# Ordering of the Pool residual subtractions in the three-way bf16 split of Q and K, across the four batches

A Trainium2 kernel in raw Bass, reviewed for correctness before it was run.

## The reference

~~~python
import numpy as np
import jax
import jax.numpy as jnp
def _softmax(x, axis=-1):
    return jax.nn.softmax(x, axis=axis)
def _gelu(x):
    return jax.nn.gelu(x, approximate=True)
def _silu(x):
    return jax.nn.silu(x)
def _sigmoid(x):
    return jax.nn.sigmoid(x)
def _layernorm(x, axis=-1, eps=1e-05):
    m = jnp.mean(x, axis=axis, keepdims=True)
    v = jnp.var(x, axis=axis, keepdims=True)
    return (x - m) / jnp.sqrt(v + eps)
def _scatter_add(tgt, idx, src, axis=0):
    return tgt.at[idx].add(src)
def _segment_sum(src, seg, n):
    return jax.ops.segment_sum(src, seg, n)
kernel_name = 'mk_prb_d1_jaxref_r8_367c42'
def setup_inputs(seed: int=0):
    np.random.seed(seed)
    _w = jnp.asarray
    def _L0_attn_setup():
        import jax, jax.numpy as jnp
        import numpy as np
        EMBED_DIM = 128
        NUM_HEADS = 16
        D_K = EMBED_DIM // NUM_HEADS
        B, T = (4, 256)
        key = jax.random.key(seed)
        k_x, k_wqkv, k_wo = jax.random.split(key, 3)
        x = jax.random.normal(k_x, (B, T, EMBED_DIM), dtype=jnp.float32)
        std = np.sqrt(2.0 / EMBED_DIM).astype(np.float32)
        W_qkv = jax.random.normal(k_wqkv, (EMBED_DIM, 3 * EMBED_DIM), dtype=jnp.float32) * std
        b_qkv = jnp.zeros((3 * EMBED_DIM,), dtype=jnp.float32)
        W_o = jax.random.normal(k_wo, (EMBED_DIM, EMBED_DIM), dtype=jnp.float32) * std
        b_o = jnp.zeros((EMBED_DIM,), dtype=jnp.float32)
        return {'x': x, 'W_qkv': W_qkv, 'b_qkv': b_qkv, 'W_o': W_o, 'b_o': b_o}
    _L0_attn_in = _L0_attn_setup()
    def _L0_ffn_setup():
        import jax, jax.numpy as jnp
        import numpy as np
        B, S, D, F, E, K = (2, 256, 128, 256, 8, 2)
        key = jax.random.key(seed)
        ks = jax.random.split(key, 5)
        scale = 0.02
        return {'x': jax.random.normal(ks[0], (B, S, D), dtype=jnp.float32), 'Wg': jax.random.normal(ks[1], (E, D), dtype=jnp.float32) * scale, 'W1': jax.random.normal(ks[2], (E, F, D), dtype=jnp.float32) * scale, 'W2': jax.random.normal(ks[3], (E, F, D), dtype=jnp.float32) * scale, 'W3': jax.random.normal(ks[4], (E, D, F), dtype=jnp.float32) * scale}
    _L0_ffn_in = _L0_ffn_setup()
    _d = {'L0_attn_x': _L0_attn_in['x'], 'L0_attn_W_qkv': _L0_attn_in['W_qkv'], 'L0_attn_b_qkv': _L0_attn_in['b_qkv'], 'L0_attn_W_o': _L0_attn_in['W_o'], 'L0_attn_b_o': _L0_attn_in['b_o'], 'L0_ffn_Wg': _L0_ffn_in['Wg'], 'L0_ffn_W1': _L0_ffn_in['W1'], 'L0_ffn_W2': _L0_ffn_in['W2'], 'L0_ffn_W3': _L0_ffn_in['W3']}
    _x0 = _d['L0_attn_x']
    _d['L0_attn_x'] = jax.random.normal(jax.random.fold_in(jax.random.key(seed), 1), (4, 512, 128), dtype=_x0.dtype)
    del _x0
    return _d
def reference(L0_attn_x, L0_attn_W_qkv, L0_attn_b_qkv, L0_attn_W_o, L0_attn_b_o, L0_ffn_Wg, L0_ffn_W1, L0_ffn_W2, L0_ffn_W3):
    def _L0_attn_ref(x, W_qkv, b_qkv, W_o, b_o):
        import jax, jax.numpy as jnp
        import numpy as np
        EMBED_DIM = 128
        NUM_HEADS = 16
        D_K = EMBED_DIM // NUM_HEADS
        B, T = (4, 256)
        Bsz, Tlen, D = x.shape
        qkv = x @ W_qkv + b_qkv
        q, k, v = jnp.split(qkv, 3, axis=-1)
        def heads(t):
            return t.reshape(Bsz, Tlen, NUM_HEADS, D_K).transpose(0, 2, 1, 3)
        q, k, v = (heads(q), heads(k), heads(v))
        scores = jnp.einsum('bhqd,bhkd->bhqk', q, k) / jnp.sqrt(jnp.float32(D_K))
        causal = jnp.tril(jnp.ones((Tlen, Tlen), dtype=bool))
        scores = jnp.where(causal[None, None], scores, -jnp.inf)
        attn = jax.nn.softmax(scores, axis=-1)
        out = jnp.einsum('bhqk,bhkd->bhqd', attn, v)
        out = out.transpose(0, 2, 1, 3).reshape(Bsz, Tlen, D)
        return out @ W_o + b_o
    def _L0_ffn_ref(x, Wg, W1, W2, W3):
        import jax, jax.numpy as jnp
        import numpy as np
        B, S, D, F, E, K = (2, 256, 128, 256, 8, 2)
        k = K
        scores = jnp.einsum('bsd,ed->bse', x, Wg)
        topk_scores, topk_idx = jax.lax.top_k(scores, k)
        topk_probs = jax.nn.softmax(topk_scores, axis=-1)
        h1 = jnp.einsum('bsd,efd->bsef', x, W1)
        h2 = jnp.einsum('bsd,efd->bsef', x, W2)
        hidden = jax.nn.silu(h1) * h2
        expert_out = jnp.einsum('bsef,edf->bsed', hidden, W3)
        onehot = jax.nn.one_hot(topk_idx, scores.shape[-1], dtype=x.dtype)
        gating = jnp.einsum('bsk,bske->bse', topk_probs, onehot)
        return jnp.einsum('bse,bsed->bsd', gating, expert_out)
    x = L0_attn_x
    xn = _layernorm(x, axis=-1)
    x = x + _L0_attn_ref(xn, L0_attn_W_qkv, L0_attn_b_qkv, L0_attn_W_o, L0_attn_b_o) + _L0_ffn_ref(xn, L0_ffn_Wg, L0_ffn_W1, L0_ffn_W2, L0_ffn_W3)
    return x
_drawn_inputs = setup_inputs
def setup_inputs(seed=0):
    import zlib
    import numpy as np
    out = dict(_drawn_inputs(seed))
    spreads = {'L0_attn_b_qkv': (0.0, 0.1), 'L0_attn_b_o': (0.0, 0.345)}
    factors = {'L0_ffn_Wg': 8.0, 'L0_ffn_W1': 8.0, 'L0_ffn_W2': 8.0, 'L0_ffn_W3': 8.0}
    for name, (base, spread) in spreads.items():
        noise = np.random.default_rng([zlib.crc32(name.encode()), seed]).standard_normal(out[name].shape)
        drawn = base * np.exp(spread * noise) if base else spread * noise
        out[name] = jnp.asarray(drawn.astype(out[name].dtype))
    for name, factor in factors.items():
        out[name] = (out[name] * factor).astype(out[name].dtype)
    return out
~~~

## The kernel before

This version failed with a data race:

~~~text
RaceCondition: Single-core race (core 0)
WRITE(early) without proper synchronization with prior op READ(early) which is Pool instruction #43, but this WRITE is only synchronized with Pool instructions through #42.
Prior Instruction I-607 :  PL TensorTensor wait:S[parts_done]>=4 out=[dt.bfloat16@parts_set+4096:[[6144, 128], [1536, 2], [1, 512]]] in=[dt.float32@early_set+2048:[[3072, 128], [1, 1024]], dt.bfloat16@parts_set+3584:[[6144, 128], [1536, 2], [1, 512]]] op=AluOpType.subtract  update:S[rest_done]++1
Current Instruction I-609 :  PL TensorTensor wait:S[parts_done]>=5 out=[dt.float32@early_set+2048:[[3072, 128], [1, 1024]]] in=[dt.float32@early_set:[[3072, 128], [1, 1024]], dt.bfloat16@parts_set:[[6144, 128], [1536, 2], [1, 512]]] op=AluOpType.subtract  update:S[rest_done]++1
~~~

~~~python
from contextlib import ExitStack
import concourse.bass as bass
from concourse import mybir
ALU = mybir.AluOpType
ACT = mybir.ActivationFunctionType
AX = mybir.AxisListType
F32 = mybir.dt.float32
BF16 = mybir.dt.bfloat16
I32 = mybir.dt.int32
U32 = mybir.dt.uint32
P = 128
HEADS = 16
DK = 8
QUAD = 4
EXPERTS = 8
TOP = 2
EPS = 1e-5
MASKED = -3.0e38
Q_PART = (0, 0, 0, 1, 1, 2)
K_PART = (0, 1, 2, 0, 1, 0)
TERM_ROWS = len(Q_PART) * DK
SHIFT_ROW = 64
SHIFT_PARTS = 3
VW = 16
ROWS = 96
CHUNKS = (((0, 0, 0),), ((1, 0, 0),), ((0, 1, 0), (0, 3, 384)), ((1, 1, 0), (1, 3, 384)), ((0, 2, 0), (1, 2, 256)))
DIAGONALS = ((0, 512, 5), (1408, 512, 2), (2304, 512, 1))
MAX_GROUPS = tuple((3, c, 1) for c in range(4)) + tuple((2, c, 1) for c in range(4)) + ((1, 0, 2), (1, 2, 2), (0, 0, 4))
NMAX = len(MAX_GROUPS)
NEXP = 2 * len(CHUNKS)
def chunk_of(c, j):
    for n, parts in enumerate(CHUNKS):
        for head, tile, col in parts:
            if (head, tile) == (c % 2, j):
                return 5 * (c // 2) + n, col
def attention_and_experts(nc, x, w_qkv, b_qkv, bqk_t, w_o, b_o, wg_t, w12_t, w3_t, out):
    B, T, D = x.shape
    F = w12_t.shape[2] // 2
    TILES = T // P
    NT = B * TILES
    QUADS = HEADS // QUAD
    STEPS = B * QUADS
    FC = F // P
    SLOTS = NT * P * TOP
    NBLK = SLOTS // P + EXPERTS - 1
    SCALE = float(DK) ** -0.5
    assert D == P and T == 512 and HEADS * DK == D and FC == 2
    with ExitStack() as ctx:
        def sb(name, shape, dt=F32):
            return ctx.enter_context(nc.sbuf_tensor(name, shape, dt))
        def bank(name):
            return ctx.enter_context(nc.psum_tensor(name, [P, 512], F32))
        def sem(name):
            return ctx.enter_context(nc.semaphore(name))
        qk_dram = nc.dram_tensor("qk_parts_dram", [B, P, 2, 3, T], BF16).ap()
        xs_dram = nc.dram_tensor("sorted_x_dram", [NBLK * P, D], F32).ap()
        ys_dram = nc.dram_tensor("sorted_y_dram", [NBLK * P, D], F32).ap()
        OTS = QUADS + 1
        wqkv = sb("wqkv", [P, 3 * D])
        wvg = sb("wvg", [P, D + EXPERTS])
        wo = sb("wo", [P, D])
        w12 = sb("w12", [P, EXPERTS, 2 * F])
        w3 = sb("w3", [P, EXPERTS, FC, D])
        bq = sb("bq", [P, 2])
        bv_row = sb("bv_row", [P, D])
        bo_row = sb("bo_row", [P, D])
        ident = sb("ident", [P, P])
        ident_bf = sb("ident_bf", [P, P], BF16)
        ones_bf = sb("ones_bf", [P, P], BF16)
        before = sb("before", [P, P], BF16)
        future = sb("future", [P, P], BF16)
        iota_e = sb("iota_e", [P, EXPERTS])
        iota_128 = sb("iota_128", [P, NT])
        iota_blk = sb("iota_blk", [P, NBLK])
        tri_e = sb("tri_e", [P, EXPERTS, EXPERTS])
        zeros = sb("zeros", [P, 1024])
        xt = sb("xt", [P, NT, D])
        xn = sb("xn", [P, NT, D])
        xa = sb("xa", [P, NT, D])
        xnT = sb("xnT", [P, B, T])
        stats = sb("stats", [P, NT, 6])
        mv = sb("mv", [P, NT, 2])
        ve = sb("ve", [P, NT])
        sd = sb("sd", [P, NT])
        rstd = sb("rstd", [P, NT])
        nmr = sb("nmr", [P, NT])
        early = sb("early", [P, 6 * T])
        qkf = early[:, 0:4 * T].rearrange("p (n w t) -> p n w t", n=2, w=2)
        rest = early[:, 4 * T:6 * T].rearrange("p (w t) -> p w t", w=2)
        parts = sb("parts", [P, 2, 2, 3, T], BF16)
        qx = sb("qx", [P, QUADS, QUAD, T], BF16)
        kx = sb("kx", [P, QUADS, QUAD, T], BF16)
        v = sb("v", [P, B, TILES, HEADS, VW])
        nmax = sb("nmax", [P, 2, QUAD, TILES])
        nmr_rows = sb("nmr_rows", [TILES * QUAD, 2, P])
        nm_rest = sb("nm_rest", [TILES * QUAD, 2, P])
        nm_parts = sb("nm_parts", [TILES * QUAD, 2, 3, P], BF16)
        probs = sb("probs", [P, 2, NEXP * 512])
        ot = sb("ot", [P, OTS, T])
        rden = sb("rden", [P, HEADS])
        on = sb("on", [P, TILES, D])
        onT = sb("onT", [P, TILES * P])
        sc = sb("sc", [P, NT, EXPERTS])
        mx = sb("mx", [P, NT, 8])
        ix = sb("ix", [P, NT, 8], U32)
        ixf = sb("ixf", [P, NT, TOP])
        onehot = sb("onehot", [P, NT * TOP, EXPERTS], BF16)
        dsc = sb("dsc", [P, NT])
        esc = sb("esc", [P, NT])
        prob = sb("prob", [P, TOP, NT])
        cnt = sb("cnt", [P, EXPERTS], BF16)
        total = sb("total", [P, EXPERTS])
        over = sb("over", [P, EXPERTS, NT])
        nblk = sb("nblk", [P, EXPERTS])
        first = sb("first", [P, EXPERTS])
        last = sb("last", [P, EXPERTS])
        first128 = sb("first128", [P, EXPERTS])
        tri_t = sb("tri_t", [P, EXPERTS, EXPERTS])
        rank = sb("rank", [P, NT * TOP, EXPERTS])
        posf = sb("posf", [P, NT * TOP])
        pos = sb("pos", [P, NT * TOP], U32)
        past = sb("past", [P, NBLK, EXPERTS])
        ebf = sb("ebf", [P, NBLK])
        eb = sb("eb", [P, NBLK], I32)
        NXS = 4
        xs = sb("xs", [P, NXS, D])
        fx = early[:, 0:3 * 512].rearrange("p (n f) -> p n f", n=3)
        th = sb("th", [P, F])
        hid = sb("hid", [P, 2, F])
        yg = early[:, 3 * 512:3 * 512 + 4 * TOP * D].rearrange("p (n c d) -> p n c d", n=4, c=TOP)
        acc = early[:, 5 * 512:6 * 512].rearrange("p (n d) -> p n d", n=4)
        SM = [bank(f"SM{i}") for i in range(2)]
        ST = [bank(f"ST{i}") for i in range(2)]
        PO = bank("PO")
        M = bank("M")
        FH = bank("FH")
        FM = bank("FM")
        s_x = [sem(f"x_in{b}") for b in range(B)]
        s_w = sem("w_in")
        s_wf = sem("ffn_w_in")
        s_const = sem("const_done")
        s_pc = sem("pool_chain")
        s_zero = sem("zeros_done")
        s_wvg = sem("wvg_done")
        s_dc = sem("dve_chain")
        s_ve = sem("var_done")
        s_sd = sem("sd_done")
        s_rstd = sem("rstd_done")
        s_xn = sem("xn_done")
        s_xa = sem("xa_done")
        s_m = sem("misc_written")
        s_mf = sem("misc_read")
        s_part = sem("parts_done")
        s_rest = sem("rest_done")
        s_bounce = sem("parts_in_dram")
        s_slot = [sem(f"qkx_in{g}") for g in range(QUADS)]
        s_shift = [sem(f"shift_in{g}") for g in range(QUADS)]
        s_kxz = sem("qkx_cleared")
        s_v = sem("v_done")
        s_v1 = sem("v_ones_done")
        s_sm = sem("scores_written")
        s_max = sem("max_done")
        s_nm = sem("negmax_parts")
        s_st = sem("scoresT_written")
        s_exp = sem("exp_done")
        s_sel = sem("causal_done")
        s_po = sem("pv_written")
        s_poz = sem("pv_cleared")
        s_ot = sem("pv_read")
        s_oh = sem("onehot_done")
        s_ds = sem("score_gap_done")
        s_es = sem("score_gap_exp")
        s_rank = sem("rank_written")
        s_pos = sem("pos_done")
        s_eb = sem("block_expert_done")
        s_xz = sem("sorted_x_cleared")
        s_xs_out = sem("sorted_x_out")
        s_xs = [sem(f"block_in{i}") for i in range(NXS)]
        s_f1 = sem("ffn_mid_written")
        s_fx = sem("ffn_mid_read")
        s_fh = sem("h_written")
        s_th = sem("tanh_done")
        s_hid = sem("hidden_done")
        s_ys = [sem(f"y_out{i}") for i in range(3)]
        s_yg = [sem(f"y_in{i}") for i in range(4)]
        s_res = sem("result_done")
        s_out = sem("out_written")
        UNITS = NBLK + 3
        FIRST_FFN = 4
        beside = {(s, k): [] for s in range(-1, STEPS + 2) for k in range(NMAX)}
        for b in range(1, B):
            beside[(0, 3 * b - 3)].append(("xnT", b))
            beside[(0, 3 * b - 2)].append(("q", b))
            beside[(0, 3 * b - 2)].append(("k", b))
            beside[(0, 3 * b - 1)].append(("v", b, 0))
            beside[(0, 3 * b)].append(("v", b, 1))
        beside[(1, 1)].append(("route",))
        for s in range(STEPS):
            beside[(s, 10)].append(("shift", s + 1))
            beside[(s, 4)].append(("pv", s - 1))
        beside[(STEPS, 0)].append(("pv", STEPS - 1))
        for b in range(B):
            s = QUADS * b + QUADS + 1
            for i in range(TILES):
                beside[(s, 1 + 2 * i if s < STEPS + 1 else 0)].append(("otT", b, i))
            beside[(s, 9 if s < STEPS + 1 else 1)].append(("onT", b))
            beside[(s, 10 if s < STEPS + 1 else 2)].append(("wo", b))
        spots = [(s, k) for s in range(FIRST_FFN, STEPS) for k in (0, 3, 6, 9)]
        for u in range(UNITS):
            beside[spots[u] if u < len(spots) else (STEPS, 3)].append(("ffn", u))
        order = [("xnT", 0), ("q", 0), ("k", 0), ("v", 0, 0), ("v", 0, 1), ("max", 0), ("shift", 0)]
        for s in range(0, STEPS + 2):
            for k in range(NMAX):
                if s + 1 < STEPS:
                    order.append(("max1", s + 1, k))
                if s < STEPS and k < NEXP:
                    order.append(("exp1", s, k))
                order += [w for w in beside[(s, k)] if not (w[0] == "shift" and w[1] >= STEPS) and not (w[0] == "pv" and w[1] < 0)]
        flat = []
        for w in order:
            flat += [("max1", w[1], k) for k in range(NMAX)] if w[0] == "max" else [w]
        order = flat
        MISC = ("xnT", "q", "k", "v", "shift", "otT", "onT", "wo")
        turn = {w: n for n, w in enumerate([w for w in order if w[0] in MISC])}
        def in_order(table):
            for w in order:
                if w[0] in table:
                    table[w[0]](*w[1:])
        x_v = x.rearrange("b (t p) d -> p b t d", p=P)
        out_v = out.rearrange("b (t p) d -> p (b t) d", p=P)
        block = ctx.enter_context(nc.Block())
        @block.sync
        def _(sp):
            for b in range(B):
                sp.dma_start(xt[:, TILES * b:TILES * (b + 1), :], x_v[:, b]).then_inc(s_x[b], 16)
            sp.dma_start(w12[:, :, :], w12_t).then_inc(s_wf, 16)
            sp.dma_start(w3[:, :, :, :], w3_t).then_inc(s_wf, 16)
            sp.wait_ge(s_zero, 1)
            for n in range(0, NBLK, 8):
                m = min(8, NBLK - n)
                sp.dma_start(xs_dram[n * P:(n + m) * P, :].rearrange("(p r) d -> p (r d)", p=P),
                             zeros[:, 0:m * D]).then_inc(s_xz, 16)
            def bounce(b):
                sp.wait_ge(s_rest, 2 * b + 2)
                sp.dma_start(qk_dram[b], parts[:, b % 2]).then_inc(s_bounce, 16)
            def quad_in(s):
                b, g = s // QUADS, s % QUADS
                if s >= QUADS:
                    sp.wait_ge(s_st, NEXP * (s - QUADS + 1))
                if g == 0:
                    sp.wait_ge(s_bounce, 16 * (b + 1))
                if s == 0:
                    sp.wait_ge(s_kxz, 2)
                if s >= QUADS:
                    sp.dma_start(qx[SHIFT_ROW:SHIFT_ROW + SHIFT_PARTS, g].rearrange("p c t -> p (c t)"),
                                 zeros[0:SHIFT_PARTS, :].bitcast(BF16)).then_inc(s_slot[g], 16)
                src = qk_dram[b].rearrange("(h d) w a t -> w a d h t", d=DK)
                hs = slice(QUAD * g, QUAD * (g + 1))
                for n in range(len(Q_PART)):
                    rows = slice(DK * n, DK * (n + 1))
                    sp.dma_start(qx[rows, g], src[0, Q_PART[n], :, hs]).then_inc(s_slot[g], 16)
                    sp.dma_start(kx[rows, g], src[1, K_PART[n], :, hs]).then_inc(s_slot[g], 16)
            def shift(s):
                g = s % QUADS
                sp.wait_ge(s_nm, s + 1)
                for a in range(SHIFT_PARTS):
                    sp.dma_start(qx[SHIFT_ROW + a:SHIFT_ROW + a + 1, g].rearrange("p c (i j) -> p (c i) j", j=P),
                                 nm_parts[:, s % 2, a, :]).then_inc(s_shift[g], 16)
            def block_in(n):
                if n == 0:
                    sp.wait_ge(s_xs_out, 16 * NT * TOP)
                if n >= NXS:
                    sp.wait_ge(s_f1, n - NXS + 1)
                sp.dma_start(xs[:, n % NXS, :], xs_dram[n * P:(n + 1) * P, :]).then_inc(s_xs[n % NXS], 16)
            def ffn(u):
                if u == 0:
                    for n in range(NXS - 1):
                        block_in(n)
                if u + NXS - 1 < NBLK:
                    block_in(u + NXS - 1)
                if u >= 3:
                    sp.wait_ge(s_fx, u + 1)
                    sp.dma_start(ys_dram[(u - 3) * P:(u - 2) * P, :], fx[:, u % 3, 384:512]).then_inc(s_ys[u % 3], 16)
            def parts_out(b):
                bounce(b)
                if b == 0:
                    for s in range(QUADS):
                        quad_in(s)
            def shift_and_next(s):
                shift(s)
                if s >= 1 and s + QUADS - 1 < STEPS:
                    quad_in(s + QUADS - 1)
            in_order({"k": parts_out, "shift": shift_and_next, "ffn": ffn})
            for t in range(NT):
                sp.wait_ge(s_res, t + 1)
                sp.dma_start(out_v[:, t, :], xt[:, t, :]).then_inc(s_out, 16)
            sp.wait_ge(s_out, 16 * NT)
        @block.gpsimd
        def _(pool):
            n_chain = [0]
            def link(ins):
                n_chain[0] += 1
                ins.then_inc(s_pc, 1)
                pool.wait_ge(s_pc, n_chain[0])
            g = nc.gpsimd
            link(g.memset(ident[:], 0.0))
            g.affine_select(out=ident[:], in_=ident[:], compare_op=ALU.not_equal, fill=1.0, base=0,
                            pattern=[[-1, P]], channel_multiplier=1).then_inc(s_const, 1)
            def normalize(b):
                pool.wait_ge(s_x[b], 16)
                pool.wait_ge(s_rstd, b + 1)
                for t in range(TILES * b, TILES * (b + 1)):
                    ins = g.tensor_scalar(xn[:, t, :], xt[:, t, :], rstd[:, t:t + 1], nmr[:, t:t + 1], ALU.mult, ALU.add)
                ins.then_inc(s_xn, 1)
            normalize(0)
            pool.wait_ge(s_const, 1)
            g.tensor_copy(ident_bf[:], ident[:]).then_inc(s_const, 1)
            link(g.memset(future[:], 0.0))
            g.affine_select(out=future[:], in_=future[:], compare_op=ALU.is_ge, fill=MASKED, base=0,
                            pattern=[[-1, P]], channel_multiplier=1).then_inc(s_const, 1)
            def rest_of(b):
                pool.wait_ge(s_part, 2 * b + 1)
                g.tensor_tensor(rest[:, :, :], qkf[:, b % 2], parts[:, b % 2, :, 0, :], ALU.subtract).then_inc(s_rest, 1)
                pool.wait_ge(s_part, 2 * b + 2)
                g.tensor_tensor(parts[:, b % 2, :, 2, :], rest[:, :, :], parts[:, b % 2, :, 1, :],
                                ALU.subtract).then_inc(s_rest, 1)
            for b in range(1, B):
                normalize(b)
            g.memset(v[:].rearrange("p a b c d -> p (a b c) d")[:, :, DK + 1:VW], 0.0)
            g.memset(v[:].rearrange("p a b c d -> p (a b c) d")[:, :, DK:DK + 1], 1.0).then_inc(s_v1, 1)
            link(g.memset(before[:], 1.0))
            g.affine_select(out=before[:], in_=before[:], compare_op=ALU.is_gt, fill=0.0, base=0,
                            pattern=[[1, P]], channel_multiplier=-1).then_inc(s_const, 1)
            g.iota(iota_e[:], [[1, EXPERTS]], base=0, channel_multiplier=0, allow_small_or_imprecise_dtypes=True)
            g.iota(iota_128[:], [[P, NT]], base=0, channel_multiplier=0, allow_small_or_imprecise_dtypes=True)
            g.iota(iota_blk[:], [[1, NBLK]], base=0, channel_multiplier=0, allow_small_or_imprecise_dtypes=True)
            link(g.memset(tri_e[:], 1.0))
            g.affine_select(out=tri_e[:], in_=tri_e[:], compare_op=ALU.is_gt, fill=0.0, base=0,
                            pattern=[[1, EXPERTS], [-1, EXPERTS]], channel_multiplier=0).then_inc(s_const, 1)
            def causal(s):
                for pair in range(2):
                    pool.wait_ge(s_exp, NEXP * s + 5 * (pair + 1))
                    for at, stride, n in DIAGONALS:
                        o = 2560 * pair + at
                        if n == 1:
                            view = probs[:, s % 2, o:o + P]
                            pattern = [[1, P]]
                        else:
                            base = 2560 * pair + at - (at % 512)
                            view = probs[:, s % 2, base:base + 512 * n].rearrange("p (a b) -> p a b", b=512)[:, :, at % 512:at % 512 + P]
                            pattern = [[0, n], [1, P]]
                        ins = g.affine_select(out=view, in_=view, compare_op=ALU.is_ge, fill=0.0, base=0,
                                              pattern=pattern, channel_multiplier=-1)
                    ins.then_inc(s_sel, 1)
            def shift(s):
                r, q = nmr_rows[:, s % 2, :], nm_parts[:, s % 2]
                e = nm_rest[:, s % 2, :]
                pool.wait_ge(s_mf, turn["shift", s] + 1)
                if s >= 2:
                    pool.wait_ge(s_shift[s % QUADS - 2 if s % QUADS >= 2 else s % QUADS + 2], 48 * ((s - 2) // QUADS + 1))
                link(g.tensor_scalar(q[:, 0, :], r, 1.0, 0.0, ALU.mult, ALU.add))
                link(g.tensor_tensor(e, r, q[:, 0, :], ALU.subtract))
                link(g.tensor_scalar(q[:, 1, :], e, 1.0, 0.0, ALU.mult, ALU.add))
                g.tensor_tensor(q[:, 2, :], e, q[:, 1, :], ALU.subtract).then_inc(s_nm, 1)
            def scatter(n0, n1):
                if n0 == 0:
                    pool.wait_ge(s_pos, 1)
                    pool.wait_ge(s_xz, 16 * ((NBLK + 7) // 8))
                    pool.wait_ge(s_xn, B)
                for n in range(n0, n1):
                    g.indirect_dma_start(out=xs_dram[:, :], out_offset=bass.IndirectOffsetOnAxis(ap=pos[:, n:n + 1], axis=0),
                                         in_=xn[:, n // TOP, :], in_offset=None).then_inc(s_xs_out, 16)
            def exp1(s, k):
                if k == NEXP - 1:
                    causal(s)
                    if s in (2, 3):
                        scatter(16 * (s - 2), 16 * (s - 1))
            in_order({"exp1": exp1, "shift": shift, "k": rest_of})
            def gather(t):
                if t == 0:
                    for i in range(3):
                        n = len([u for u in range(3, UNITS) if u % 3 == i])
                        pool.wait_ge(s_ys[i], 16 * n)
                if t >= 4:
                    pool.wait_ge(s_res, t - 3)
                for c in range(TOP):
                    g.indirect_dma_start(out=yg[:, t % 4, c, :], out_offset=None, in_=ys_dram[:, :],
                                         in_offset=bass.IndirectOffsetOnAxis(ap=pos[:, TOP * t + c:TOP * t + c + 1], axis=0)
                                         ).then_inc(s_yg[t % 4], 16)
            for t in range(NT):
                gather(t)
        @block.scalar
        def _(act):
            a = nc.scalar
            act.dma_start(wqkv[:, :], w_qkv).then_inc(s_w, 16)
            act.dma_start(bq[:, :], bqk_t).then_inc(s_w, 16)
            act.dma_start(wvg[:, D:D + EXPERTS], wg_t).then_inc(s_w, 16)
            act.dma_start(bv_row[:, :], b_qkv[2 * D:3 * D].rearrange("(a d) -> a d", a=1).to_broadcast([P, D])).then_inc(s_w, 16)
            act.dma_start(bo_row[:, :], b_o.rearrange("(a d) -> a d", a=1).to_broadcast([P, D])).then_inc(s_w, 16)
            act.dma_start(wo[:, :], w_o).then_inc(s_w, 16)
            for b in range(B):
                act.wait_ge(s_ve, b + 1)
                a.activation(sd[:, TILES * b:TILES * (b + 1)], ve[:, TILES * b:TILES * (b + 1)], ACT.Sqrt).then_inc(s_sd, 1)
            def xnT_read(b):
                act.wait_ge(s_m, turn["xnT", b] + 1)
                a.copy(xnT[:, b, :], M[:, :]).then_inc(s_mf, 1)
            def k_parts(b):
                act.wait_ge(s_mf, turn["k", b] + 1)
                if b >= 2:
                    act.wait_ge(s_bounce, 16 * (b - 1))
                a.copy(parts[:, b % 2, :, 0, :], qkf[:, b % 2]).then_inc(s_part, 1)
                act.wait_ge(s_rest, 2 * b + 1)
                a.copy(parts[:, b % 2, :, 1, :], rest[:, :, :]).then_inc(s_part, 1)
            def exp1(s, k):
                n = NEXP * s + k
                act.wait_ge(s_st, n + 1)
                if s >= 2 and k == 0:
                    act.wait_ge(s_po, s - 1)
                a.activation(probs[:, s % 2, 512 * k:512 * (k + 1)], ST[n % 2][:, :], ACT.Exp).then_inc(s_exp, 1)
            def pv(s):
                act.wait_ge(s_po, s + 1)
                if s >= OTS:
                    act.wait_ge(s_m, turn["otT", (s - OTS) // QUADS, TILES - 1] + 1)
                a.copy(ot[:, s % OTS, :], PO[:, :]).then_inc(s_ot, 1)
            def ffn(u):
                if u == 0:
                    act.wait_ge(s_rest, 2 * B)
                act.wait_ge(s_f1, u + 1)
                if u >= 6:
                    act.wait_ge(s_ys[u % 3], 16 * (u // 3 - 1))
                a.copy(fx[:, u % 3, :], FM[:, :]).then_inc(s_fx, 1)
                if 1 <= u <= NBLK:
                    act.wait_ge(s_fh, u)
                    if u >= 2:
                        act.wait_ge(s_hid, u - 1)
                    a.activation(th[:, :], FH[:, 0:F], ACT.Tanh, scale=0.5).then_inc(s_th, 1)
            def route():
                act.wait_ge(s_ds, 1)
                a.activation(esc[:, :], dsc[:, :], ACT.Exp).then_inc(s_es, 1)
            def onT_read(b):
                act.wait_ge(s_m, turn["onT", b] + 1)
                a.copy(onT[:, :], M[:, :]).then_inc(s_mf, 1)
            in_order({"xnT": xnT_read, "k": k_parts, "exp1": exp1, "pv": pv, "ffn": ffn, "route": route, "onT": onT_read})
        @block.vector
        def _(dve):
            e = nc.vector
            n_chain = [0]
            def link(ins):
                n_chain[0] += 1
                ins.then_inc(s_dc, 1)
                dve.wait_ge(s_dc, n_chain[0])
            e.memset(zeros[:], 0.0).then_inc(s_zero, 1)
            for b in range(B):
                ts = slice(TILES * b, TILES * (b + 1))
                dve.wait_ge(s_x[b], 16)
                for t in range(TILES * b, TILES * (b + 1)):
                    ins = e.bn_stats(stats[:, t, :], xt[:, t, :])
                link(ins)
                for t in range(TILES * b, TILES * (b + 1)):
                    ins = e.bn_aggr(mv[:, t, :], stats[:, t, :])
                link(ins)
                e.tensor_scalar(ve[:, ts], mv[:, ts, 1], EPS, None, ALU.add).then_inc(s_ve, 1)
                dve.wait_ge(s_sd, b + 1)
                link(e.reciprocal(rstd[:, ts], sd[:, ts]))
                e.scalar_tensor_tensor(out=nmr[:, ts], in0=mv[:, ts, 0], scalar=-1.0, in1=rstd[:, ts],
                                       op0=ALU.mult, op1=ALU.mult).then_inc(s_rstd, 1)
                if b == 0:
                    dve.wait_ge(s_w, 16 * 6)
                    e.tensor_copy(wvg[:, 0:D], wqkv[:, 2 * D:3 * D]).then_inc(s_wvg, 1)
                    e.memset(qx[0:ROWS].rearrange("p a b c -> p (a b c)").bitcast(U32), 0).then_inc(s_kxz, 1)
                    link(e.memset(kx[0:ROWS].rearrange("p a b c -> p (a b c)").bitcast(U32), 0))
                    e.memset(kx[SHIFT_ROW:SHIFT_ROW + SHIFT_PARTS].rearrange("p a b c -> p (a b c)"), 1.0).then_inc(s_kxz, 1)
            e.memset(ones_bf[:], 1.0)
            e.memset(PO[:, :], 0.0).then_inc(s_poz, 1)
            e.tensor_tensor(xa[:, :, :], xt[:, :, :], bo_row[:, None, :].to_broadcast([P, NT, D]), ALU.add).then_inc(s_xa, 1)
            def q_read(b):
                dve.wait_ge(s_m, turn["q", b] + 1)
                if b >= 2:
                    dve.wait_ge(s_rest, 2 * b - 3)
                e.tensor_scalar(qkf[:, b % 2, 0, :], M[:, :], bq[:, 0:1], SCALE, ALU.add, ALU.mult).then_inc(s_mf, 1)
            def k_read(b):
                dve.wait_ge(s_m, turn["k", b] + 1)
                e.tensor_scalar(qkf[:, b % 2, 1, :], M[:, :], bq[:, 1:2], None, ALU.add).then_inc(s_mf, 1)
            def v_read(b, half):
                dve.wait_ge(s_m, turn["v", b, half] + 1)
                m = M[:, :].rearrange("p (t c) -> p t c", t=2)
                for i in range(2):
                    t = 2 * half + i
                    e.tensor_tensor(v[:, b, t, :, 0:DK], m[:, i, 0:D].rearrange("p (h d) -> p h d", d=DK),
                                    bv_row[:, :].rearrange("p (h d) -> p h d", d=DK), ALU.add).then_inc(s_v, 1)
                t = TILES * b + 2 * half
                e.tensor_copy(sc[:, t:t + 2, :], m[:, :, D:D + EXPERTS]).then_inc(s_mf, 1)
            def max1(s, k):
                n = NMAX * s + k
                i, c, heads = MAX_GROUPS[k]
                dve.wait_ge(s_sm, n + 1)
                if k == 0 and s >= 2:
                    dve.wait_ge(s_m, turn["shift", s - 2] + 1)
                w = P * (i + 1)
                e.tensor_reduce(nmax[:, s % 2, c:c + heads, i], SM[n % 2][:, 0:heads * w].rearrange("p (c w) -> p c w", w=w),
                                AX.X, ALU.max, negate=True).then_inc(s_max, 1)
            def shift(s):
                dve.wait_ge(s_m, turn["shift", s] + 1)
                if s >= 2:
                    dve.wait_ge(s_nm, s - 1)
                e.tensor_copy(nmr_rows[:, s % 2, :], M[0:TILES * QUAD, 0:P]).then_inc(s_mf, 1)
            def otT(b, i):
                dve.wait_ge(s_m, turn["otT", b, i] + 1)
                m = M[:, :].rearrange("p (h r) -> p h r", r=32)
                link(e.reciprocal(rden[:, :], m[:, :, DK]))
                if b:
                    dve.wait_ge(s_m, turn["onT", b - 1] + 1)
                e.tensor_tensor(on[:, i, :].rearrange("p (h d) -> p h d", d=DK), m[:, :, 0:DK],
                                rden[:, :, None].to_broadcast([P, HEADS, DK]), ALU.mult).then_inc(s_mf, 1)
            def wo_read(b):
                dve.wait_ge(s_m, turn["wo", b] + 1)
                dve.wait_ge(s_xa, 1)
                ts = slice(TILES * b, TILES * (b + 1))
                e.tensor_tensor(xa[:, ts, :], M[:, :].rearrange("p (t d) -> p t d", d=D), xa[:, ts, :], ALU.add).then_inc(s_mf, 1)
            def ffn(u):
                if 1 <= u <= NBLK:
                    n = u - 1
                    dve.wait_ge(s_th, u)
                    link(e.scalar_tensor_tensor(out=th[:, :], in0=th[:, :], scalar=1.0, in1=FH[:, 0:F],
                                                op0=ALU.add, op1=ALU.mult))
                    if n >= 2:
                        dve.wait_ge(s_f1, n + 1)
                    e.scalar_tensor_tensor(out=hid[:, n % 2, :], in0=th[:, :], scalar=0.5, in1=FH[:, F:2 * F],
                                           op0=ALU.mult, op1=ALU.mult).then_inc(s_hid, 1)
            def route():
                dve.wait_ge(s_const, 5)
                dve.wait_ge(s_mf, turn["v", B - 1, 1] + 1)
                for t in range(NT):
                    ins = e.max(mx[:, t, :], sc[:, t, :])
                link(ins)
                e.tensor_tensor(dsc[:, :], mx[:, :, 1], mx[:, :, 0], ALU.subtract).then_inc(s_ds, 1)
                for t in range(NT):
                    ins = e.max_index(ix[:, t, :], mx[:, t, :], sc[:, t, :])
                link(ins)
                link(e.tensor_copy(ixf[:, :, :], ix[:, :, 0:TOP]))
                oh = onehot[:, :, :]
                e.tensor_tensor(oh, ixf[:, :, :].rearrange("p t k -> p (t k)")[:, :, None].to_broadcast([P, NT * TOP, EXPERTS]),
                                iota_e[:, None, :].to_broadcast([P, NT * TOP, EXPERTS]), ALU.is_equal).then_inc(s_oh, 1)
                dve.wait_ge(s_oh, 1)
                with nc.allow_low_precision(reason="counts up to 32 are exact"):
                    e.tensor_reduce(cnt[:, :], oh.rearrange("p n e -> p e n"), AX.X, ALU.add).then_inc(s_oh, 1)
                dve.wait_ge(s_es, 1)
                link(e.tensor_scalar(dsc[:, :], esc[:, :], 1.0, None, ALU.add))
                link(e.reciprocal(prob[:, 0, :], dsc[:, :]))
                e.tensor_tensor(prob[:, 1, :], prob[:, 0, :], esc[:, :], ALU.mult)
                dve.wait_ge(s_rank, 1)
                link(e.tensor_copy(total[:, :], FH[:, NT * TOP * EXPERTS:NT * TOP * EXPERTS + EXPERTS]))
                link(e.tensor_tensor(over[:, :, :], total[:, :, None].to_broadcast([P, EXPERTS, NT]),
                                     iota_128[:, None, :].to_broadcast([P, EXPERTS, NT]), ALU.is_gt))
                link(e.tensor_reduce(nblk[:, :], over[:, :, :], AX.X, ALU.add))
                link(e.tensor_tensor(tri_t[:, :, :], tri_e[:, :, :], nblk[:, None, :].to_broadcast([P, EXPERTS, EXPERTS]), ALU.mult))
                link(e.tensor_reduce(first[:, :], tri_t[:, :, :], AX.X, ALU.add))
                e.tensor_tensor(last[:, :], first[:, :], nblk[:, :], ALU.add)
                link(e.tensor_scalar(first128[:, :], first[:, :], float(P), None, ALU.mult))
                link(e.tensor_tensor(rank[:, :, :], FH[:, 0:NT * TOP * EXPERTS].rearrange("p (n e) -> p n e", e=EXPERTS),
                                     first128[:, None, :].to_broadcast([P, NT * TOP, EXPERTS]), ALU.add))
                link(e.tensor_tensor(rank[:, :, :], rank[:, :, :], oh, ALU.mult))
                link(e.tensor_reduce(posf[:, :], rank[:, :, :], AX.X, ALU.add))
                e.tensor_copy(pos[:, :], posf[:, :]).then_inc(s_pos, 1)
                link(e.tensor_tensor(past[:, :, :], iota_blk[:, :, None].to_broadcast([P, NBLK, EXPERTS]),
                                     last[:, None, :].to_broadcast([P, NBLK, EXPERTS]), ALU.is_ge))
                link(e.tensor_reduce(ebf[:, :], past[:, :, :], AX.X, ALU.add))
                e.tensor_scalar(eb[:, :], ebf[:, :], float(EXPERTS - 1), None, ALU.min).then_inc(s_eb, 1)
            in_order({"q": q_read, "k": k_read, "v": v_read, "max1": max1, "shift": shift, "otT": otT, "wo": wo_read,
                      "ffn": ffn, "route": route})
            for t in range(NT):
                dve.wait_ge(s_yg[t % 4], 16 * TOP * (t // 4 + 1))
                link(e.scalar_tensor_tensor(out=acc[:, t % 4, :], in0=yg[:, t % 4, 0, :], scalar=prob[:, 0, t:t + 1],
                                            in1=xa[:, t, :], op0=ALU.mult, op1=ALU.add))
                e.scalar_tensor_tensor(out=xt[:, t, :], in0=yg[:, t % 4, 1, :], scalar=prob[:, 1, t:t + 1],
                                       in1=acc[:, t % 4, :], op0=ALU.mult, op1=ALU.add).then_inc(s_res, 1)
        @block.tensor
        def _(pe):
            t_ = nc.tensor
            def my_turn(*w):
                if turn[w] > 0:
                    pe.wait_ge(s_mf, turn[w])
            def xnT_(b):
                my_turn("xnT", b)
                if b == 0:
                    pe.wait_ge(s_const, 1)
                pe.wait_ge(s_xn, b + 1)
                for i in range(TILES):
                    ins = t_.transpose(M[:, P * i:P * (i + 1)], xn[:, TILES * b + i, :], ident[:, :])
                ins.then_inc(s_m, 1)
            def q_(b):
                my_turn("q", b)
                if b == 0:
                    pe.wait_ge(s_w, 16 * 6)
                t_.matmul(M[:, :], wqkv[:, 0:D], xnT[:, b, :], start=True, stop=True).then_inc(s_m, 1)
            def k_(b):
                my_turn("k", b)
                t_.matmul(M[:, :], wqkv[:, D:2 * D], xnT[:, b, :], start=True, stop=True).then_inc(s_m, 1)
            def v_(b, half):
                my_turn("v", b, half)
                if b == 0:
                    pe.wait_ge(s_wvg, 1)
                for i in range(2):
                    t = 2 * half + i
                    ins = t_.matmul(M[:, 256 * i:256 * i + D + EXPERTS], xnT[:, b, P * t:P * (t + 1)], wvg[:, :],
                                    start=True, stop=True)
                ins.then_inc(s_m, 1)
            def max1(s, k):
                n = NMAX * s + k
                g = s % QUADS
                if k == 0:
                    pe.wait_ge(s_slot[g], (16 * 12 if s < QUADS else 16 * 12 + 16 * 13 * (s // QUADS)))
                if n == 0:
                    pe.wait_ge(s_const, 3)
                if n >= 2:
                    pe.wait_ge(s_max, n - 1)
                i, c0, heads = MAX_GROUPS[k]
                w = P * (i + 1)
                bank = SM[n % 2]
                for c in range(heads):
                    t_.matmul(bank[:, w * c:w * (c + 1)], qx[0:ROWS, g, c0 + c, P * i:P * (i + 1)],
                              kx[0:ROWS, g, c0 + c, 0:w], start=(c == 0), stop=False, skip_group_check=True)
                for c in range(heads):
                    at = w * c + P * i
                    ins = t_.matmul(bank[:, at:at + P], ident_bf[:, :], future[:, :], start=False, stop=(c == heads - 1),
                                    skip_group_check=True)
                ins.then_inc(s_sm, 1)
            def shift(s):
                my_turn("shift", s)
                pe.wait_ge(s_max, NMAX * (s + 1))
                t_.transpose(M[0:TILES * QUAD, 0:P], nmax[:, s % 2, :, :].rearrange("p c i -> p (c i)"),
                             ident[:, :]).then_inc(s_m, 1)
            def exp1(s, k):
                n = NEXP * s + k
                g = s % QUADS
                if k == 0:
                    pe.wait_ge(s_shift[g], 48 * (s // QUADS + 1))
                if n >= 2:
                    pe.wait_ge(s_exp, n - 1)
                for m, (c, j, at) in enumerate(CHUNKS[k % 5]):
                    h = 2 * (k // 5) + c
                    w = T - P * j
                    ins = t_.matmul(ST[n % 2][:, at:at + w], kx[0:ROWS, g, h, P * j:P * (j + 1)],
                                    qx[0:ROWS, g, h, P * j:T], start=(m == 0), stop=True, skip_group_check=True)
                ins.then_inc(s_st, 1)
            def pv(s):
                b, g = s // QUADS, s % QUADS
                pe.wait_ge(s_sel, 2 * (s + 1))
                if s >= 1:
                    pe.wait_ge(s_ot, s)
                if g == 0:
                    pe.wait_ge(s_v, TILES * (b + 1))
                if s == 0:
                    pe.wait_ge(s_v1, 1)
                    pe.wait_ge(s_poz, 1)
                for j in range(TILES):
                    w = T - P * j
                    for c in range(QUAD):
                        n, at = chunk_of(c, j)
                        o = 512 * n + at
                        ins = t_.matmul(PO[32 * c:32 * c + VW, P * j:T], v[:, b, j, QUAD * g + c, :],
                                        probs[:, s % 2, o:o + w], start=(j == 0), stop=(j == TILES - 1))
                ins.then_inc(s_po, 1)
            def otT(b, i):
                my_turn("otT", b, i)
                pe.wait_ge(s_ot, QUADS * (b + 1))
                for g in range(QUADS):
                    ins = t_.transpose(M[:, P * g:P * (g + 1)], ot[:, (QUADS * b + g) % OTS, P * i:P * (i + 1)], ident[:, :])
                ins.then_inc(s_m, 1)
            def onT_(b):
                my_turn("onT", b)
                for i in range(TILES):
                    ins = t_.transpose(M[:, P * i:P * (i + 1)], on[:, i, :], ident[:, :])
                ins.then_inc(s_m, 1)
            def wo_(b):
                my_turn("wo", b)
                for i in range(TILES):
                    ins = t_.matmul(M[:, D * i:D * (i + 1)], onT[:, P * i:P * (i + 1)], wo[:, :], start=True, stop=True)
                ins.then_inc(s_m, 1)
            def route():
                pe.wait_ge(s_oh, 2)
                N = NT * TOP
                oh = onehot[:, :, :].rearrange("p n e -> p (n e)")
                t_.matmul(FH[:, 0:N * EXPERTS], before[:, :], oh, start=True, stop=False, skip_group_check=True)
                for d in range(1, N):
                    t_.matmul(FH[:, d * EXPERTS:N * EXPERTS], ones_bf[:, :], oh[:, 0:(N - d) * EXPERTS],
                              start=False, stop=(d == N - 1), skip_group_check=True)
                t_.matmul(FH[:, N * EXPERTS:(N + 1) * EXPERTS], ones_bf[:, :], cnt[:, :],
                          start=False, stop=True, skip_group_check=True).then_inc(s_rank, 1)
            def ffn(u):
                if u == 0:
                    pe.wait_ge(s_eb, 1)
                    pe.wait_ge(s_wf, 32)
                if u >= 1:
                    pe.wait_ge(s_fx, u)
                if u < NBLK:
                    pe.wait_ge(s_xs[u % NXS], 16 * (u // NXS + 1))
                src = xs[:, u % NXS, :]
                if u < NBLK:
                    ins = t_.transpose(FM[:, 0:P], src, ident[:, :])
                if 2 <= u < NBLK + 2:
                    pe.wait_ge(s_hid, u - 1)
                    h = hid[:, (u - 2) % 2, :]
                    for c in range(FC):
                        ins = t_.transpose(FM[:, P * (c + 1):P * (c + 2)], h[:, P * c:P * (c + 1)], ident[:, :])
                elif u < 2:
                    for c in range(FC):
                        ins = t_.transpose(FM[:, P * (c + 1):P * (c + 2)], src, ident[:, :])
                if u >= 3:
                    e3 = t_.value_load(eb[0:1, u - 3:u - 2], min_val=0, max_val=EXPERTS - 1)
                    for c in range(FC):
                        ins = t_.matmul(FM[:, 384:512], fx[:, (u - 1) % 3, P * (c + 1):P * (c + 2)],
                                        w3[:, bass.ds(e3, 1), c, :], start=(c == 0), stop=(c == FC - 1), skip_group_check=True)
                else:
                    ins = t_.transpose(FM[:, 384:512], src, ident[:, :])
                ins.then_inc(s_f1, 1)
                if 1 <= u <= NBLK:
                    e1 = t_.value_load(eb[0:1, u - 1:u], min_val=0, max_val=EXPERTS - 1)
                    if u >= 2:
                        pe.wait_ge(s_hid, u - 1)
                    t_.matmul(FH[:, :], fx[:, (u - 1) % 3, 0:P], w12[:, bass.ds(e1, 1), :], start=True, stop=True).then_inc(s_fh, 1)
            in_order({"xnT": xnT_, "q": q_, "k": k_, "v": v_, "max1": max1, "shift": shift, "exp1": exp1, "pv": pv,
                      "otT": otT, "onT": onT_, "wo": wo_, "route": route, "ffn": ffn})
_OUTS = [((4, 512, 128), 'float32')]
def kernel(**inputs):
    import numpy as _np
    import concourse.bacc as _bacc
    from concourse import mybir as _mybir
    from concourse.bass_utils import run_bass_kernel_spmd as _run
    a = {k: _np.asarray(t) for k, t in inputs.items()}
    E, F, D = a['L0_ffn_W1'].shape
    w12 = _np.concatenate([a['L0_ffn_W1'], a['L0_ffn_W2']], axis=1).transpose(2, 0, 1)
    w3 = a['L0_ffn_W3'].transpose(2, 0, 1).reshape(F // 128, 128, E, D).transpose(1, 2, 0, 3)
    laid = {
        'x': a['L0_attn_x'], 'w_qkv': a['L0_attn_W_qkv'], 'b_qkv': a['L0_attn_b_qkv'],
        'bqk_t': a['L0_attn_b_qkv'][:2 * D].reshape(2, D).T, 'w_o': a['L0_attn_W_o'],
        'b_o': a['L0_attn_b_o'], 'wg_t': a['L0_ffn_Wg'].T, 'w12_t': w12, 'w3_t': w3,
    }
    nc = _bacc.Bacc("TRN2", target_bir_lowering=False, num_devices=1)
    arrays, args = {}, []
    for name, t in laid.items():
        t = _np.ascontiguousarray(t)
        arrays[f"in_{name}_dram"] = t
        args.append(nc.dram_tensor(f"in_{name}_dram", t.shape, _mybir.dt.from_np(t.dtype), kind="ExternalInput").ap())
    for i, (shape, dtype) in enumerate(_OUTS):
        dt = _mybir.dt.from_np(_np.dtype(dtype))
        args.append(nc.dram_tensor(f"out_{i}_dram", shape, dt, kind="ExternalOutput").ap())
    attention_and_experts(nc, *args)
    r = _run(nc, [arrays], core_ids=[0])
    got = tuple(r.results[0][f"out_{i}_dram"] for i in range(len(_OUTS)))
    return got[0]
~~~

## The change

The kernel splits fp32 Q and K into three bf16 parts: ScalarE makes the casts and Pool makes the subtractions, using one shared `rest` buffer for all batches. The change makes Pool wait, from the second batch on, until its own previous pair of subtractions has completed before it overwrites `rest`. This orders the reported write after the earlier read and leaves the double buffering of `qkf` and `parts` as it was.

~~~diff
--- before.py
+++ after.py
@@ -319,8 +319,10 @@
             g.affine_select(out=future[:], in_=future[:], compare_op=ALU.is_ge, fill=MASKED, base=0,
                             pattern=[[-1, P]], channel_multiplier=1).then_inc(s_const, 1)
             def rest_of(b):
                 pool.wait_ge(s_part, 2 * b + 1)
+                if b:
+                    pool.wait_ge(s_rest, 2 * b)
                 g.tensor_tensor(rest[:, :, :], qkf[:, b % 2], parts[:, b % 2, :, 0, :], ALU.subtract).then_inc(s_rest, 1)
                 pool.wait_ge(s_part, 2 * b + 2)
                 g.tensor_tensor(parts[:, b % 2, :, 2, :], rest[:, :, :], parts[:, b % 2, :, 1, :],
                                 ALU.subtract).then_inc(s_rest, 1)
~~~

## The check

The check is the build for the chip, then a run in the instruction-level simulator with its race detector on. The run must end, and the outputs must be finite and agree with the reference within bounds. The ways it can end:

A. it passes
B. a data race: two accesses to the same memory (SBUF, PSUM or DRAM) that nothing orders, a PSUM bank conflict among them
C. a semaphore race: a wait that different increments can meet, or an increment or clear that is not ordered with a wait and can change what the wait sees
D. deadlock or hang: instructions wait on each other for ever, whether the build finds the cycle, the simulator stops, or the run times out
E. NaN or inf turns up in an output or on the way
F. wrong values: finite, but they differ from the reference by more than the check allows
G. a read of memory that was never written or still holds another tile's data, or an access out of bounds
H. the build refuses the kernel: no space, an operand or instruction that the hardware rules do not allow, or a check of the builder such as low-precision accumulation
I. the chip stops the program with an error

## The review, before the run

**The reported race.** I-607 is the second subtraction of b=1 (`parts_done>=4`) and I-609 is the first of b=2 (`parts_done>=5`). `rest_of(b)` now waits `s_rest >= 2*b`. Only Pool increments `s_rest`, twice per batch, so the value is exactly 2b when both earlier operations are complete. The wait cannot block forever. ScalarE's read of `rest` for b-1 is its increment 2b of `s_part`, which `s_part >= 2*b+1` covers. This race is closed.

**`qkf`.** `q_read(b)` waits `s_rest >= 2*b-3`, the first subtraction of b-2. That subtraction waited for ScalarE's copy, so both readers are done. Safe.

**`parts` and `s_bounce`: least trust.** `parts` has two slots. `k_parts(b)` waits `s_bounce >= 16*(b-1)` before it refills slot `b % 2`. Batches 1 to 3 are projected inside step 0, with `k` at (0,1), (0,4) and (0,7).
- SP runs `bounce(0)` and then `quad_in(0)`, which waits for 16. The wait for 16 in `k_parts(2)` is therefore unambiguous.
- SP then runs `bounce(1)` and `bounce(2)` with nothing between them except `s_rest >= 6`. That chain goes back through Pool and ScalarE only to `s_bounce >= 16`, which is `bounce(0)`.
- Nothing orders `bounce(2)` after the completion of `bounce(1)`, and both increment the same semaphore.
- `k_parts(3)` waits for 32 to learn that `bounce(1)` has finished reading `parts[:, 1]`. The value 32 is 16 from `bounce(0)` plus any 16 of the 32 increments from `bounce(1)` and `bounce(2)`.
- `quad_in(4)` (32) has the same ambiguity, because `bounce(3)` is issued before this wait.

The Trainium skill page "DMA: Bandwidth & Descriptors" warns that two DMAs in flight on one semaphore can satisfy a wait before the older one has landed. Other streams here avoid this with `s_x` per batch, `s_slot` and `s_shift` per quad, and `s_ys`, `s_xs` and `s_yg` per slot. Timing probably lets `bounce(1)` finish first, since two copies and two Pool operations separate the issues. A detector that treats one issuing queue as FIFO would accept it.

**`early` overlay.** ScalarE waits `s_rest >= 2*B` before the first `fx` write. `yg` and `acc` follow through `s_fx`, `s_ys` and `s_yg`. Safe.

**FFN ring.** NBLK is 39, UNITS is 42 and there are 48 spots. The wait `s_ys[u%3] >= 16*(u//3-1)` matches the DMAs issued for that residue. `xs`, `hid`, `th`, `FH` and `FM` each have a matching wait. The 13 stores per residue match the gather's wait. Safe.

**Shift path.** `nm_parts` reuse waits on `s_shift[(s-2)%4]`, `nmr_rows` on `s_nm >= s-1`, and `nmax` on PE's transpose. `nm_rest` reuse is covered by the links of the intervening shift. Safe.

**Bank `M`.** `s_mf` has increments from both VectorE and ScalarE, but PE's `my_turn` serialises them. Safe.

**Attention buffers.** `probs` reuse waits `s_po >= s-1`. `ot` has five slots guarded by the last `otT` of the earlier batch. `PO` is zeroed before the full-bank copy. Diagonal offsets 0, 1408, 1920 and 2304 match `CHUNKS`. Safe.

**Routing.** `s_const` reaches 5, the DVE chain is linked, and `FH` is released through `s_eb`. Block counts fit in 39. Safe.

**Numerics and initialisation.** The mask of -3e38 stays finite, three bf16 parts carry about 24 bits, and sorted rows are cleared before the scatter. No NaN source was found.

**Deadlock.** Pool meets rest 0, shift 0, rest 1 to 3, then causal 0. Each needed ScalarE, SP or PE event comes earlier in its own program. No cycle was found.

Chances: A 0.37, B 0.10, C 0.43, D 0.02, E 0.01, F 0.03, G 0.02, H 0.01, I 0.01.

Forecast: C

## The result

The version failed with a semaphore race.

~~~text
SemaphoreRace: Activation (I-1146) waits for semaphore $120 parts_in_dram >= 32, which can be met by SP (I-121) (incremented it to 32) and also by SP (I-123) (incremented it to 48): on hardware the wait may pass after either.
~~~

## The repair

A later version passed the same check. Against the failing version:

~~~diff
--- before.py
+++ after.py
@@ -152,7 +152,7 @@
         s_mf = sem("misc_read")
         s_part = sem("parts_done")
         s_rest = sem("rest_done")
-        s_bounce = sem("parts_in_dram")
+        s_bounce = [sem(f"parts_in_dram{b}") for b in range(B)]
         s_slot = [sem(f"qkx_in{g}") for g in range(QUADS)]
         s_shift = [sem(f"shift_in{g}") for g in range(QUADS)]
         s_kxz = sem("qkx_cleared")
@@ -242,13 +242,13 @@
                              zeros[:, 0:m * D]).then_inc(s_xz, 16)
             def bounce(b):
                 sp.wait_ge(s_rest, 2 * b + 2)
-                sp.dma_start(qk_dram[b], parts[:, b % 2]).then_inc(s_bounce, 16)
+                sp.dma_start(qk_dram[b], parts[:, b % 2]).then_inc(s_bounce[b], 16)
             def quad_in(s):
                 b, g = s // QUADS, s % QUADS
                 if s >= QUADS:
                     sp.wait_ge(s_st, NEXP * (s - QUADS + 1))
                 if g == 0:
-                    sp.wait_ge(s_bounce, 16 * (b + 1))
+                    sp.wait_ge(s_bounce[b], 16)
                 if s == 0:
                     sp.wait_ge(s_kxz, 2)
                 if s >= QUADS:
@@ -409,7 +409,7 @@
             def k_parts(b):
                 act.wait_ge(s_mf, turn["k", b] + 1)
                 if b >= 2:
-                    act.wait_ge(s_bounce, 16 * (b - 1))
+                    act.wait_ge(s_bounce[b - 2], 16)
                 a.copy(parts[:, b % 2, :, 0, :], qkf[:, b % 2]).then_inc(s_part, 1)
                 act.wait_ge(s_rest, 2 * b + 1)
                 a.copy(parts[:, b % 2, :, 1, :], rest[:, :, :]).then_inc(s_part, 1)
~~~

## Why

**The fault.** All four stores of `parts` to DRAM count on one semaphore: `sp.dma_start(qk_dram[b], parts[:, b % 2]).then_inc(s_bounce, 16)`. ScalarE uses its running total to learn that one particular store has finished: `act.wait_ge(s_bounce, 16 * (b - 1))`, for b >= 2. At b = 3 that is a wait for 32, meant to say that `bounce(1)` has finished reading `parts[:, 1]`.

**Who is who.** ScalarE waits on `s_bounce` only in `k_parts(2)`, for 16, and in `k_parts(3)`, for 32, so I-1146 belongs to `k_parts(3)`. SP issues the four stores in batch order, so the increment to 32 (I-121) is `bounce(1)` and the increment to 48 (I-123) is `bounce(2)`.

**Order of events on SP.**
1. `bounce(0)` is issued. `quad_in(0)` follows and waits for 16, so this store is complete before SP goes further. The wait for 16 in `k_parts(2)` therefore has one meaning.
2. `shift(0)` follows, then `bounce(1)` at spot (0,1). Nothing on SP waits for it to complete before `bounce(2)` is issued.
3. `bounce(2)` at (0,4) waits only for `s_rest >= 6`. The sixth increment is Pool's second subtraction of b = 2. That needs ScalarE's copies in `k_parts(2)`, which ask no more of `s_bounce` than 16, already supplied by `bounce(0)`.

So `bounce(1)` and `bounce(2)` can be in flight together. With 16 already present, 32 is reached by any 16 of their 32 increments. `bounce(3)` is not a candidate for this wait: it needs `s_rest >= 8`, which comes only after `k_parts(3)` has passed it. This agrees with the message naming exactly two increments.

**Relation to the change.** The new wait `pool.wait_ge(s_rest, 2 * b)` does not touch `s_bounce`, and the `s_bounce` lines are the same in both versions. The earlier run stopped at the data race on `rest`; the failing run reports this fault instead. The repair keeps the new wait and passes, so it was a sufficient cure for the first report.

**The repair.** It gives each batch its own semaphore. `bounce(b)` increments `s_bounce[b]`, and `k_parts(b)` waits `s_bounce[b - 2] >= 16`. Each semaphore gets 16 from exactly one DMA, so a value of 16 proves that this store has completed. That is a cure and not a silencing: the wait now names the store whose read must end. The increment and the ScalarE wait remove the reported case, and the declaration serves both.

The line in `quad_in` must change with them, and it removes a hazard of the same kind. By the counts, the old wait for 32 in `quad_in(4)` came after `bounce(3)` had been issued, so stores of other batches could have filled it. The old wait for 64 in `quad_in(12)` needed all four stores. No run reported these waits; the tool names one wait only. No line of the repair is unrelated.

**What is not settled.** Whether `bounce(2)` could really overtake `bounce(1)` at this timing is not shown. A smaller variant, in which SP waits for the preceding store before issuing the next, is not run.

## On a chip

It can do harm: `k_parts(3)` could overwrite `parts[:, 1]` while `bounce(1)` is still reading it, so that wrong Q and K parts of batch 1 reach `qk_dram[1]`. The Trainium skill page "DMA: Bandwidth & Descriptors" describes this filling of a shared count by a later DMA's early engine completions, with stale data observed on trn2 in another program. For this kernel no chip run is shown, and at least two Pool subtractions and one ScalarE copy lie between the increment that releases `bounce(1)` and the issue of `bounce(2)`, so how often it would strike is unknown.

## The review in hindsight

The review forecast the right letter and named the wait that the tool reported. The deciding step was to follow what `bounce(2)` depends on back to its root: "That chain goes back through Pool and ScalarE only to `s_bounce >= 16`, which is `bounce(0)`." From there it counted 16 plus any 16 of 32. It also rightly cleared the wait for 16, because `quad_in(0)` separates `bounce(0)` from the rest.

One supporting remark was too strong: "two copies and two Pool operations separate the issues". The new Pool wait for `s_rest >= 4` does hold both subtractions of b = 2 behind the event that releases `bounce(1)`. Of ScalarE's two copies, only the second is held, by its wait for `s_rest >= 5`; the first may run before `bounce(1)` is issued. This makes the expected gap smaller but does not change the conclusion.

## What to carry to other kernels

When several DMAs increment one semaphore and a wait wants a particular one of them, list every increment that can be in flight before that wait passes. If the next DMA can be issued before the earlier one is known complete, a total short of all the increments issued does not say which has landed, even when one engine issues them in order. Give each transfer its own semaphore, or each slot one if you have checked that a slot's next transfer is issued only after its last one is known complete. After a fix for one reported race, review the neighbouring handshakes that the fix left alone, since a run that stops at its first report may hide them.
